# A change to a kernel

A Trainium2 kernel in Tile for eight cores. Each change is traced through the code before it is run; then its result is given, and at the end why.

## The inputs

From the reference program:

~~~python
kernel_name = 'mk_perceiver_d1_seqx_r2_522e7c'
~~~

The reference program's inputs, by name, type and shape, before any split over the cores:

~~~text
x: bfloat16 [1, 256, 512]
ctx_1024: bfloat16 [1, 25088, 512]
L0_xattn_Wq: bfloat16 [512, 512]
L0_xattn_Wk: bfloat16 [512, 512]
L0_xattn_Wv: bfloat16 [512, 512]
L0_xattn_gq: bfloat16 [32]
L0_xattn_bq: bfloat16 [32]
L0_xattn_gk: bfloat16 [32]
L0_xattn_bk: bfloat16 [32]
L0_xattn_Wp: bfloat16 [512, 512]
L0_xattn_bp: bfloat16 [512]
L0_attn_qkv_w: bfloat16 [512, 1536]
L0_attn_qkv_b: bfloat16 [1536]
L0_attn_out_w: bfloat16 [512, 512]
L0_attn_out_b: bfloat16 [512]
L0_ffn_ln_g: bfloat16 [512]
L0_ffn_ln_b: bfloat16 [512]
L0_ffn_router_w: bfloat16 [512, 8]
L0_ffn_up_W: bfloat16 [8, 512, 2048]
L0_ffn_up_b: bfloat16 [8, 2048]
L0_ffn_down_W: bfloat16 [8, 2048, 512]
L0_ffn_down_b: bfloat16 [8, 512]
L0_ffn_spec0_W: bfloat16 [2, 2048, 2048]
L0_ffn_spec0_b: bfloat16 [2, 2048]
L0_ffn_ln0_g: bfloat16 [2, 2048]
L0_ffn_ln0_b: bfloat16 [2, 2048]
L0_ffn_spec1a_W: bfloat16 [2, 2048, 1024]
L0_ffn_spec1a_b: bfloat16 [2, 1024]
L0_ffn_spec1b_W: bfloat16 [2, 1024, 2048]
L0_ffn_spec1b_b: bfloat16 [2, 2048]
L0_ffn_ln1_g: bfloat16 [2, 2048]
L0_ffn_ln1_b: bfloat16 [2, 2048]
L0_ffn_spec2_W: bfloat16 [2, 2048, 2048]
L0_ffn_spec2_b: bfloat16 [2, 2048]
~~~

## The kernel

This version passes the check below. Parts that the changes do not touch are left out, as marked.

~~~python
from contextlib import ExitStack
import ml_dtypes
import numpy as np
import concourse.bass as bass
from concourse import mybir
BF = mybir.dt.bfloat16
F32 = mybir.dt.float32
I32 = mybir.dt.int32
ACT = mybir.ActivationFunctionType
OP = mybir.AluOpType
ALL = ("core_a", "core_b", "hbm")
GRP = [list(range(8))]
AX = mybir.AxisListType.X
def input_shard_spec():
    p = "L0_ffn_"
    s = {"ctx_1024": (None, ALL, None)}
    s[p + "up_W"] = (None, None, ALL)
    s[p + "up_b"] = (None, ALL)
    s[p + "down_W"] = (None, ALL, None)
    for n in ("spec0_W", "spec1a_W", "spec1b_W", "spec2_W"):
        s[p + n] = (None, None, ALL)
    for n in ("spec0_b", "ln0_g", "ln0_b", "spec1a_b", "spec1b_b", "ln1_g", "ln1_b", "spec2_b"):
        s[p + n] = (None, ALL)
    return s
def kernel(tc, ins, outs):
    nc = tc.nc
    V, S, P, G, D = nc.vector, nc.scalar, nc.tensor, nc.gpsimd, nc.sync
# ... lines 28 to 35 left out
    tri = np.tile((np.arange(32)[:, None] <= np.arange(32)[None, :]).astype(np.float32), (4, 1))
    msk = np.broadcast_to((np.arange(8)[None, :] < np.arange(8)[:, None]).astype(np.float32)[:, None, :], (8, 128, 8)).copy()
    cst = np.concatenate([np.eye(128, dtype=np.float32), cen, tri], 1).astype(ml_dtypes.bfloat16)
    cst_d = nc.inline_tensor(cst, name="cst_c")
# ... lines 40 to 42 left out
    with es:
        W = es.enter_context(tc.sbuf_pool(name="persist", bufs=1))
        def T(shape, dt=BF, name=None):
            return W.tile(shape, dt, name=name)
        def rsqrt(pool, xin, yout, shape, iters, tag, flat=False):
            y = pool.tile(shape, F32, name=tag + "_y", tag=tag + "_y")
            t = pool.tile(shape, F32, name=tag + "_t", tag=tag + "_t")
            fl = (lambda a: a.rearrange("p a b -> p (a b)")) if flat else (lambda a: a)
            xin, yout, y, t = fl(xin), fl(yout), fl(y[:]), fl(t[:])
            V.tensor_scalar(y.bitcast(I32), xin.bitcast(I32), -0.5, float(0x5F3759DF), OP.mult, OP.add)
            for i in range(iters):
                V.scalar_tensor_tensor(t, y, -0.5, y, OP.mult, OP.mult)
                V.tensor_mul(t, t, xin)
                V.scalar_tensor_tensor(yout if i == iters - 1 else y, t, 1.5, y, OP.add, OP.mult)
        wpT = T([128, 4, 512], name="wpT")
        warm = T([128, 512], name="warm")
# ... lines 59 to 75 left out
        ones5 = T([128, 128], name="ones5")
        mw = {n: T([128, 8 if n in ("up", "down") else 2, k, w], name=n) for n, k, w in
              (("up", 4, 256), ("spec1a", 16, 128), ("spec0", 16, 256), ("spec1b", 8, 256), ("spec2", 16, 256), ("down", 2, 512))}
        R = {}
        es.enter_context(tc.manual_schedule(engines={mybir.EngineType.PE, mybir.EngineType.DVE, mybir.EngineType.Pool,
                                                     mybir.EngineType.Activation, mybir.EngineType.SP}))
        st1 = ExitStack()
        A = st1.enter_context(tc.sbuf_pool(name="s1", bufs=1))
        wkv = A.tile([128, 4, 2, 512], BF, name="wkv")
        qT = [A.tile([128, 2, 256], BF, name="qT%d" % j) for j in range(2)]
        PS = st1.enter_context(tc.psum_pool(name="ps1", bufs=1))
        mtn = iter(range(1000))
        def mt(bank, dt=F32, name="mt"):
            return PS.tile([128, 512] if dt == F32 else [128, 4, 128], dt, name="%s%d" % (name, mtn.__next__()), offset=2048 * bank)
        a0 = ExitStack()
        A0 = a0.enter_context(tc.sbuf_pool(name="s0", bufs=1))
        xn_ = A0.tile([128, 2, 512], BF, name="xnat")
        wk_n = [A0.tile([128, 2, 512], BF, name="wk_n"), mw["down"][:, 0]]
        wq_n = [A0.tile([128, 2, 512], BF, name="wq_n"), mw["down"][:, 1]]
        gr = A0.tile([4, 4, 32], BF, name="gr")
        rows = A.tile([80, 128], BF, name="rows")
        cT = [A.tile([128, 4, 512], BF, name="cT%d" % c, tag="cT%d" % c) for c in range(6)]
        cTs = A.tile([128, 4, 128], BF, name="cTs")
# ... lines 99 to 103 left out
        def load_chunk(c):
            D.dma_start_transpose(out=cT[c][:], in_=ctx[0, 512 * c:512 * c + 512])
        D.dma_start(out=xn_[:], in_=x[0].rearrange("(t p) c -> p t c", p=128))
        S.dma_start(out=cstt[:], in_=cst_d[:])
        def load_qk(j):
            for t, n in ((wq_n, "Wq"), (wk_n, "Wk")):
                D.dma_start(out=t[j] if j else t[j][:], in_=xa(n)[256 * j:256 * j + 256].rearrange("(o p) c -> p o c", p=128))
        def load_v(j):
            D.dma_start_transpose(out=wkv[:, :, j, 256:], in_=xa("Wv")[j * 256:j * 256 + 256])
# ... lines 113 to 125 left out
        wqT = A.tile([128, 4, 512], BF, name="wqT")
        xlT = A.tile([128, 4, 256], BF, name="xlT")
        def prep_w(nat, dst, bank, j, k, evac):
            ps = mt(bank)
            for c in range(2):
                for o in range(2):
                    P.matmul(ps[:, c * 256 + o * 128:c * 256 + o * 128 + 128], lhsT=nat[j][:, o, (2 * k + c) * 128:(2 * k + c) * 128 + 128],
                             rhs=cent, start=c == 0 and o == 0, stop=True, skip_group_check=True)
            evac(dst[:, 2 * k:2 * k + 2], ps[:].rearrange("p (c n) -> p c n", c=2))
        def wq_dst(j):
            return wqT[:, :, 256 * j:256 * j + 256]
        def wk_dst(j):
            return wkv[:, :, j, :256]
        xst = A0.tile([128, 2, 6], F32, name="xst")
        xmv = A0.tile([128, 2, 2], F32, name="xmv")
        xln = A0.tile([128, 2, 512], BF, name="xln")
# ... lines 142 to 147 left out
        ps = [mt(4 + t, BF) for t in range(2)]
# ... lines 149 to 152 left out
        for k in range(2):
            prep_w(wq_n, wq_dst(0), k, 0, k, S.copy)
        for i in range(1):
            P.matmul(wps[:], lhsT=warm[:, :128], rhs=warm[:], start=True, stop=True)
        ss4 = A0.tile([128, 3, 16], F32, name="ss4")
        sq4 = A0.tile([128, 3, 512], BF, name="sq4")
        r4 = A0.tile([128, 3, 16], F32, name="r4")
        n4 = [(A if i == 2 else A0).tile([128, 512], BF, name="n4_%d" % i) for i in range(3)]
        def cTile(u):
            p, t = divmod(u, 25)
            return cTs[:] if t == 24 else cT[t // 4][:, :, (t % 4) * 128:(t % 4) * 128 + 128]
        def kv_mm(ps, u):
            for c in range(4):
                for g in range(4):
                    P.matmul(ps[32 * g:32 * g + 32], lhsT=cTile(u)[:, c, 32 * g:32 * g + 32], rhs=wkv[:, c, u // 25],
                             start=c == 0, stop=c == 3, tile_position=(0, 32 * g), skip_group_check=True)
        def q_mm(ps, j):
            for t in range(2):
                for c in range(4):
                    P.matmul(ps[:, t * 256:t * 256 + 256], lhsT=xlT[:, c, t * 128:t * 128 + 128], rhs=wqT[:, c, 256 * j:256 * j + 256],
                             start=c == 0 and t == 0, stop=c == 3, skip_group_check=True)
        def half_mm(ps, a, o):
            for u in (a, a + 1):
                for c in range(4):
                    P.matmul(ps[:, (u - a) * 256:(u - a) * 256 + 256], lhsT=cTile(u)[:, c], rhs=wkv[:, c, 0, o:o + 256],
                             start=c == 0 and u == a, stop=c == 3, skip_group_check=True)
        kvt = {}
        def kv_tile(a):
            kvt[a] = A.tile([128, 2, 512], BF, name="kv%d" % a, tag="kv", bufs=8)
            return kvt[a]
        kh_t = {}
        def khtile(a):
            kh_t[a] = A.tile([128, 4, 128], BF, name="kh%d" % a, tag="kh", bufs=5)
            return kh_t[a]
        h32 = lambda a: a.rearrange("p (h d) -> p h d", d=32)
        prep_w(wk_n, wk_dst(0), 6, 0, 0, V.tensor_copy)
        prep_w(wk_n, wk_dst(0), 2, 0, 1, S.copy)
        gps = mt(7, BF, "gps")
        P.transpose(gps[:, 0, :4], gr[:].rearrange("a b d -> a (b d)"), ident[:4, :4])
# ... lines 192 to 194 left out
        xve = A.tile([128, 2], F32, name="xve")
# ... lines 196 to 202 left out
        def kv_step(u, bank=7, e=None):
            if u % 2 == 0:
                kv_tile(u)
            ps = mt(bank)
            kv_mm(ps, u)
            (e or V.tensor_copy)(kvt[u - u % 2][:, u % 2], ps[:])
        def red4(i):
            V.tensor_reduce(out=ss4[:, i], in_=sq4[:, i].rearrange("p (h d) -> p h d", d=32), axis=AX, op=OP.add)
        def newton(x_, y_, u_, o_):
            ops = [lambda: V.tensor_scalar(y_.bitcast(I32), x_.bitcast(I32), -0.5, float(0x5F3759DF), OP.mult, OP.add)]
            for i in range(2):
                ops += [lambda: V.scalar_tensor_tensor(u_, y_, -0.5, y_, OP.mult, OP.mult),
                        lambda: V.tensor_mul(u_, u_, x_),
                        lambda i=i: V.scalar_tensor_tensor(o_ if i else y_, u_, 1.5, y_, OP.add, OP.mult)]
            return ops
        def mul4(i, t):
            c = slice(256 * t, 256 * t + 256)
            V.tensor_tensor(out=h32(n4[i][:, c]), in0=h32(p4[i][:, c]), in1=r4[:, i, 8 * t:8 * t + 8].unsqueeze(2).to_broadcast([128, 8, 32]), op=OP.mult)
        def tr4(i, bank):
            ps = mt(bank, BF)
            for j in range(4):
                P.transpose(ps[:, j], n4[i][:, j * 128:j * 128 + 128], ident)
            return ps
        fl = lambda a: a.rearrange("p a b -> p (a b)")
        red4(0)
        for t in range(2):
            S.activation(r4[:, 0, 8 * t:8 * t + 8], ss4[:, 0, 8 * t:8 * t + 8], ACT.Abs_reciprocal_sqrt, bias=xve[:, t:t + 1], scale=1 / 32)
        red4(1)
        S.activation(r4[:, 1], ss4[:, 1], ACT.Abs_reciprocal_sqrt, bias=eps[:, 0:1], scale=1 / 32)
        S.activation(sq4[:, 2], p4[2][:], ACT.Square)
        S.activation(dum[:], r4[0:1, 1, 0:1], ACT.Sigmoid)
        pv0 = mt(5)
        half_mm(pv0, 0, 256)
        for t in range(2):
            mul4(0, t)
        ps = tr4(0, 3)
        S.activation(qT[0][:].rearrange("p j (t q) -> p t j q", t=2), ps[:].rearrange("p (t j) q -> p t j q", t=2), ACT.Identity,
                     bias=gqs[:, 1:2], scale=gqs[:, 0:1])
        for t in range(2):
            mul4(1, t)
        ps = tr4(1, 2)
        red4(2)
        V.tensor_scalar(khtile(0)[:], ps[:], gk, bk, OP.mult, OP.add)
        S.copy(kv_tile(0)[:, :, 256:], pv0[:].rearrange("p (u n) -> p u n", u=2))
        kv_tile(2)
        kv_step(4, 7, S.copy)
        V.tensor_scalar(ss4[:, 2], ss4[:, 2], 1 / 32, 1e-5, OP.mult, OP.add)
        y4, u4 = [A0.tile([128, 16], F32, name=n) for n in ("y4", "u4")]
        for o in newton(ss4[:, 2], y4[:], u4[:], r4[:, 2]):
            o()
        kv_step(5, 6)
        for t in range(2):
            mul4(2, t)
        a0.close()
        A1 = st1.enter_context(tc.sbuf_pool(name="s1b", bufs=1, reuse_waits="tile"))
        sq_t, ss_t, rs_t, kr_t = {}, {}, {}, {}
        def k_sq(a, e=None):
            sq_t[a] = A1.tile([128, 2, 256], BF, name="sq%d" % a, tag="sq", bufs=2)
            (e or G.tensor_mul)(sq_t[a][:], kvt[a][:, :, :256], kvt[a][:, :, :256])
        def k_red(a):
            s_ = a // 4
            if a % 4 == 0:
                ss_t[s_] = A1.tile([128, 3, 16], F32, name="ss%d" % s_, tag="ss", bufs=2)
                if a == 48:
                    V.memset(ss_t[s_][:], 32.0)
            V.tensor_reduce(out=ss_t[s_][:, (a // 2) % 2], in_=sq_t[a][:].rearrange("p u (h d) -> p (u h) d", d=32), axis=AX, op=OP.add)
        def newton_ops(s_):
            rs_t[s_] = A1.tile([128, 3, 16], BF, name="rs%d" % s_, tag="rs", bufs=3)
            y = A1.tile([128, 48], F32, name="ny", tag="ny", bufs=2)
            w = A1.tile([128, 48], F32, name="nu", tag="nu", bufs=2)
            n = 2
            x_ = fl(ss_t[s_][:, :2])
            return [lambda: V.tensor_scalar(x_, x_, 1 / 32, 1e-5, OP.mult, OP.add)] + newton(
                fl(ss_t[s_][:, :n]), y[:, :16 * n], w[:, :16 * n], fl(rs_t[s_][:, :n]))
        def norm(src, r, name, dma=True, eng=G):
            kn = A1.tile([128, 2, 256], BF, name="kn" + name, tag="kn", bufs=3)
            r = r[:].rearrange("p (u h) -> p u h", u=2)
            for u in range(2):
                eng.tensor_tensor(out=h32(kn[:, u]), in0=h32(src[:, u, :256]), in1=r[:, u].unsqueeze(2).to_broadcast([128, 8, 32]), op=OP.mult)
            if not dma:
                return kn
            kr = A1.tile([128, 4, 128], BF, name="kr" + name, tag="kr", bufs=3)
            D.dma_start_transpose(out=kr[:], in_=kn[:].rearrange("p u n -> p (u n)"))
            return kr
        def k_norm(a, eng=G):
            kr_t[a] = norm(kvt[a], rs_t[a // 4][:, (a // 2) % 2], str(a), a != 4, eng)
        def k_pe(a, bank):
            ps = mt(bank, BF)
            for j in range(4):
                P.transpose(ps[:, j], kr_t[a][:, j // 2, (j % 2) * 128:(j % 2) * 128 + 128], ident)
            kr_t[a] = ps
        def k_fin(a):
            V.tensor_scalar(khtile(a)[:], kr_t[a][:], gk, bk, OP.mult, OP.add)
        ats, ot = {}, {}
        xi = [0]
        def s_row(u):
            kh = kh_t[u - u % 2]
            X = []
            for _ in range(2):
                X.append(PS.tile([128, 2, 512], F32, name="sp%d" % xi[0], offset=4096 * (xi[0] % 3)))
                xi[0] += 1
            for jj in range(2):
                for g in range(4):
                    r = slice(32 * g, 32 * g + 32)
                    P.matmul(X[g // 2][:, g % 2, jj * 256:jj * 256 + 256], lhsT=kh[r, 2 * (u % 2) + jj], rhs=qT[u // 25][r, jj],
                             start=True, stop=True, tile_position=(32 * g, 0))
            if u in (4, 5):
                at = ats[u] = mw["spec2"][:, u - 4, :8].rearrange("p (k a) n -> p k (a n)", a=2)
            else:
                at = ats[u] = A1.tile([128, 4, 512], BF, name="at%d" % u, tag="at", bufs=6)
            for i in range(2):
                S.activation(at[:, 2 * i:2 * i + 2], X[i][:], ACT.Sigmoid)
        def av(u):
            jp, t = divmod(u, 25)
            if t == 0:
                ot[jp] = PS.tile([128, 2, 256], F32, name="OT%d" % jp, offset=6 * 2048)
            vv = kvt[u - u % 2]
            for jj, g in [(jj, 2 * gg + g) for gg in range(2) for jj in range(2) for g in range(2)] if u == 49 else [(jj, g) for jj in range(2) for g in range(4)]:
                P.matmul(ot[jp][32 * g:32 * g + 32, jj], lhsT=vv[:, u % 2, 256 + (4 * jj + g) * 32:256 + (4 * jj + g) * 32 + 32],
                         rhs=ats[u][:, g, jj * 256:jj * 256 + 256], start=t == 0 and jj == 0, stop=t == 24,
                         tile_position=(0, 32 * g), skip_group_check=True)
            if t == 24:
                (S.copy if jp else V.tensor_copy)(osb[:, :, 2 * jp:2 * jp + 2].rearrange("p s j q -> p j s q"), ot[jp][:].rearrange("p j (s q) -> p j s q", s=8))
        def load_rest():
            n = 0
            yield lambda: D.dma_start(out=xown[:], in_=x[0, bass.ds(pid * 32, 32), :])
            for key, ap in (("bp", xa("bp").rearrange("(a p) -> a p", p=128)),
                            ("ob", la("out_b").rearrange("(a p) -> a p", p=128)),
                            ("lng", f("ln_g").rearrange("(a p) -> a p", p=128)),
                            ("lnb", f("ln_b").rearrange("(a p) -> a p", p=128)),
                            *[(k, f(k).rearrange("e (i p) -> (e i) p", p=128)) for k in
                              ("up_b", "spec0_b", "ln0_g", "ln0_b", "spec1a_b", "spec1b_b", "ln1_g", "ln1_b", "spec2_b")]):
                m = ap.shape[0]
                yield lambda n=n, m=m, ap=ap: D.dma_start(out=rows[n:n + m], in_=ap)
                R[key] = n
                n += m
            R["n"] = n
            yield lambda: D.dma_start(out=mask[:], in_=msk_d[bass.ds(pid, 1)].rearrange("a p r -> (a p) r"))
            yield lambda: D.dma_start(out=idf[:], in_=idf_d[:])
            yield lambda: D.dma_start(out=rw[:], in_=f("router_w").rearrange("(c p) e -> p c e", p=128))
        def load_big():
            for h in range(2):
                yield lambda h=h: D.dma_start_transpose(out=wpT[:, :, 256 * h:256 * h + 256], in_=xa("Wp")[256 * h:256 * h + 256])
            for h in range(4):
                yield lambda h=h: D.dma_start(out=qkvw[:, h], in_=la("qkv_w")[128 * h:128 * h + 128])
            for j in range(4):
                yield lambda j=j: D.dma_start(out=outw[32 * j:32 * j + 32], in_=la("out_w")[128 * j:128 * j + 128].rearrange("(g d) n -> d g n", g=4))
            for e in (1, 5, 0, 4, 2, 6, 3, 7):
                yield lambda e=e: D.dma_start(out=mw["up"][:, e], in_=f("up_W")[e].rearrange("(c p) n -> p c n", p=128))
            for n, h in (("spec1a", 2), ("spec0", 4), ("spec1b", 2), ("spec2", 4)):
                k = mw[n].shape[2] // h
                for e in range(2):
                    for i in range(h):
                        yield lambda n=n, e=e, i=i, k=k: D.dma_start(out=mw[n][:, e, i * k:i * k + k], in_=f(n + "_W")[e, i * k * 128:(i + 1) * k * 128].rearrange("(k p) n -> p k n", p=128))
            for e in (3, 7, 2, 0, 4, 6, 1, 5):
                yield lambda e=e: D.dma_start(out=mw["down"][:, e], in_=f("down_W")[e].rearrange("(i p) n -> p i n", p=128))
        loads, bigs = list(load_rest()), list(load_big())
        def next_load(q):
            if q:
                q.pop(0)()
        load_chunk(3)
        for o in loads:
            o()
        qk1 = A.tile([128, 2, 256], BF, name="qk1")
        nops = {}
        def newt(s_, i, j):
            if s_ not in nops:
                nops[s_] = newton_ops(s_)
            for o in nops[s_][i:j]:
                o()
        def early(h):
            m = h % 4
            if m == 3 and 7 <= h < 49:
                k_fin(h + 1)
            elif m == 0 and 8 <= h < 48:
                k_fin(h + 2)
            elif h == 5:
                k_fin(6)
            if h == 24:
                V.tensor_scalar(qT[1][:].rearrange("p j (t q) -> p t j q", t=2), R["q1"][:].rearrange("p (t j) q -> p t j q", t=2),
                                gqs[:, 0:1], gqs[:, 1:2], OP.mult, OP.add)
        def late(h):
            m, s_ = h % 4, h // 4 + 1
            if h == 1:
                newt(1, 0, 4)
            elif m == 2 and 2 < h < 44:
                k_red(h + 6)
            elif m == 3 and s_ <= 11:
                if 3 < h < 43:
                    k_red(h + 7)
                if h > 3:
                    newt(s_ + 1, 0, 3)
            elif m == 0 and 4 <= h <= 44:
                newt(s_, 3, 8)
                k_norm(4 * s_)
                if 4 * s_ + 2 < 50:
                    k_norm(4 * s_ + 2)
            elif h == 9:
                G.tensor_mul(sqq, qk1[:], qk1[:])
            elif h == 13:
                V.tensor_reduce(out=ssq[:], in_=sqq.rearrange("p u (h d) -> p (u h) d", d=32), axis=AX, op=OP.add)
                for t in range(2):
                    V.tensor_scalar(ssq[:, 8 * t:8 * t + 8], ssq[:, 8 * t:8 * t + 8], 1 / 32, xve[:, t:t + 1], OP.mult, OP.add)
            elif h in (17, 21):
                for o in nq1[:4] if h == 17 else nq1[4:]:
                    o()
                if h == 21:
                    R["q1"] = norm(qk1, rsq, "q1")
        sqq = mw["spec2"][:, 0, 8:10]
        ssq, yq, uq = [A.tile([128, 16], F32, name=n) for n in ("ssq", "yq", "uq")]
        rsq = A.tile([128, 16], BF, name="rsq")
        nq1 = newton(ssq[:], yq[:], uq[:], rsq[:])
        rsum = W.tile([128, 2, 4], F32, name="rsum")
        rmean = W.tile([128, 2, 4], BF, name="rmean")
        xTc = W.tile([128, 4, 32], F32, name="xTc")
        obc = W.tile([128, 4], F32, name="obc")
        mx = W.tile([128, 32], F32, name="mx")
        def centre_weights(k, w):
            for c in range(4):
                yield lambda c=c: V.tensor_reduce(out=rsum[:, k, c:c + 1], in_=w[:, c], axis=AX, op=OP.add)
            yield lambda: V.tensor_scalar(rsum[:, k], rsum[:, k], 1 / 512, None, OP.mult)
            yield lambda: V.tensor_copy(rmean[:, k], rsum[:, k])
            for c in range(4):
                yield lambda c=c: V.tensor_scalar(w[:, c], w[:, c], rsum[:, k, c:c + 1], None, OP.subtract)
        def col(k, i=0, m=1):
            return cols[:, R[k] + i:R[k] + i + m]
        def own_rows():
            n = R["n"]
            ps = mt(7, BF, "rowps")
            P.transpose(ps[:, 0, :n], rows[:n], ident[:n, :n])
            V.tensor_copy(cols[:, :n], ps[:, 0, :n])
        def own_x():
            ps = mt(7, BF, "xops")
            for c in range(4):
                P.transpose(ps[:, c, :32], xown[:, c * 128:c * 128 + 128], ident[:32, :32])
            V.tensor_tensor(out=xTp[:], in0=ps[:, :, :32], in1=col("bp", 0, 4).unsqueeze(2).to_broadcast([128, 4, 32]), op=OP.add)
            V.tensor_copy(xb[:, :4], xTp[:])
            V.tensor_copy(xb[:, 4, :4], col("ob", 0, 4))
        def own_mean():
            ps = mt(7, F32, "xmean")
            for c in range(4):
                P.matmul(ps[:, :32], lhsT=ones5[:], rhs=xb[:, c], start=c == 0, stop=c == 3)
            for c in range(4):
                P.matmul(ps[:, 32:33], lhsT=ones5[:], rhs=xb[:, 4, c:c + 1], start=False, stop=c == 3, skip_group_check=True)
            V.tensor_copy(mo[:], ps[:, 32:33])
            V.tensor_tensor(out=xTc[:], in0=xTp[:], in1=ps[:, :32].unsqueeze(1).to_broadcast([128, 4, 32]), op=OP.subtract)
            V.tensor_scalar(mx[:], ps[:, :32], mo[:], None, OP.add)
            V.tensor_scalar(obc[:], col("ob", 0, 4), mo[:], None, OP.subtract)
        xb = A.tile([128, 5, 32], BF, name="xb")
        mo = A.tile([128, 1], F32, name="mo")
        prep = [o for k, w in enumerate((wpT, outw)) for o in centre_weights(k, w)]
        for h in range(50):
            if h not in (5, 6, 7):
                s_row(h)
            for a in {7: (0, 1), 8: (2, 3), 9: (4,), 46: (41, 42), 47: (43, 44), 48: (45, 46), 49: (47,)}.get(h, (h - 5,) if h >= 10 else ()):
                av(a)
            early(h)
            u = h + 9
            if h == 0:
                kv_step(6)
                k_sq(4)
                ps = tr4(2, 6)
                V.tensor_scalar(khtile(2)[:], ps[:], gk, bk, OP.mult, OP.add)
                k_red(4)
            elif h == 1:
                kv_step(7)
                k_sq(6, V.tensor_mul)
                kv_step(8, 6, S.copy)
                k_red(6)
            elif h == 2:
                kv_step(9)
                prep_w(wk_n, wk_dst(1), 6, 1, 0, S.copy)
                newt(1, 4, 8)
                k_norm(4, V)
                k_norm(6)
                k_sq(8, V.tensor_mul)
            elif h == 3:
                kv_tile(10)
                ps = mt(7)
                kv_mm(ps, 10)
                prep_w(wk_n, wk_dst(1), 6, 1, 1, S.copy)
                k_pe(4, 5)
                k_fin(4)
                V.tensor_copy(kvt[10][:, 0], ps[:])
                k_red(8)
            elif h == 4:
                kv_step(11)
                s_row(5)
                ps = mt(6)
                half_mm(ps, 2, 256)
                k_sq(10, V.tensor_mul)
                k_red(10)
                newt(2, 0, 3)
                V.tensor_copy(kvt[2][:, :, 256:], ps[:].rearrange("p (u n) -> p u n", u=2))
                kv_step(12)
            elif h == 5:
                s_row(6)
                kv_step(13)
                prep_w(wq_n, wq_dst(1), 6, 1, 0, V.tensor_copy)
                k_sq(12)
                kv_step(14)
                prep_w(wq_n, wq_dst(1), 6, 1, 1, S.copy)
            elif h == 6:
                s_row(7)
                kv_step(15)
                ps = mt(6)
                q_mm(ps, 1)
                S.copy(qk1[:].rearrange("p t n -> p (t n)"), ps[:])
                k_sq(14)
            elif u < 50:
                kv_step(u)
                if u % 2 or u == 49:
                    k_sq(u - 1)
            late(h)
            if h == 5:
                load_v(1)
            if h in (3, 6):
                load_chunk(4 + h // 6)
            if h == 9:
                D.dma_start_transpose(out=cTs[:, :, :64], in_=ctx[0, 3072:3136])
            if h >= 5 and h not in (6, 9):
                for _ in range(2 if h > 42 else (1, 2, 1, 1)[h % 4] if h > 15 else (0, 2, 1, 1)[h % 4]):
                    next_load(bigs)
            if h > 41:
                if h < 45:
                    (own_rows, own_x, own_mean)[h - 42]()
                else:
                    for _ in range(5):
                        if prep:
                            prep.pop(0)()
        while bigs:
            next_load(bigs)
        for u in (48, 49):
            av(u)
        st1.close()
        def bcast(pairs, kind):
            with tc.collective(replica_groups=GRP, shared_outs=[d for d, _, _ in pairs], sems=1) as cc:
                (r,) = cc.sems
                tot = 0
                for d, s, pat in pairs:
                    kw = dict(sizes=pat[1]) if pat[1] else {}
                    kw[kind] = pat[0]
                    tot += cc.remote_dma_broadcast_einops(d, s, remote_sem=r, **kw)
                cc.wait_inc(r, tot, acquire=[d for d, _, _ in pairs])
        AG = ("R p f -> S p R f", None)
        A2A = ("R p S f -> S p R f", None)
        W2 = es.enter_context(tc.sbuf_pool(name="late", bufs=1, reuse_waits="tile"))
        dnb = W2.tile([8, 512], BF, name="dnb")
        D.dma_start(out=dnb[:], in_=f("down_b")[:])
        PX = es.enter_context(tc.psum_pool(name="ps2", bufs=1, reuse_waits="tile"))
        C = es.enter_context(tc.sbuf_pool(name="s2r", bufs=1, reuse_waits="tile"))
        s2 = ExitStack()
        B = s2.enter_context(tc.sbuf_pool(name="s2", bufs=1, reuse_waits="tile"))
        qb = B.tile([1, 1536], BF, name="qb")
        D.dma_start(out=qb[:], in_=la("qkv_b").rearrange("(a c) -> a c", a=1))
        pn = iter(range(1000))
        def pt(name, bank, shape=(128, 4, 32), dt=F32):
            return PX.tile(list(shape), dt, name="%s_%d" % (name, next(pn)), offset=2048 * bank)
        def dummies(n, bank=7):
            ps = pt("wps", bank, (128, 512))
            for _ in range(n):
                P.matmul(ps[:], lhsT=warm[:, :128], rhs=warm[:], start=True, stop=True)
        bcast([(oall[:], osb[:].rearrange("p s j q -> p s (j q)"), A2A)], "rearrange")
        dummies(4)
        ps = pt("osum", 0)
        for r in range(8):
            P.matmul(ps[:].rearrange("p j q -> p (j q)"), lhsT=ident, rhs=oall[:, r], start=r == 0, stop=r == 7)
        oT = B.tile([128, 4, 32], BF, name="oT")
        V.tensor_copy(oT[:], ps[:])
        def proj(w, n, src, name, off=0, bank=2):
            ps = pt(name, bank, (128, n, 32))
            for o in range(n):
                for c in range(4):
                    P.matmul(ps[:, o], lhsT=w[:, c, off + o * 128:off + o * 128 + 128], rhs=src[:, c],
                             start=o == 0 and c == 0, stop=c == 3, skip_group_check=True)
            return ps
        def bc4(a):
            return a.unsqueeze(1).to_broadcast([128, 4, 32])
        def cb(k, i=0, m=4):
            return col(k, i, m).unsqueeze(2).to_broadcast([128, m, 32])
        def variance(d, name):
            q = B.tile([128, 4, 32], BF, name=name + "q")
            V.tensor_mul(q[:], d[:], d[:])
            ps = pt(name + "v", 1, (128, 32))
            for c in range(4):
                P.matmul(ps[:], lhsT=ones5[:], rhs=q[:, c], start=c == 0, stop=c == 3)
            return ps
        def mean_of(k, src):
            ps = pt("pm", 0, (128, 32))
            for c in range(4):
                P.matmul(ps[:], lhsT=rmean[:, k, c:c + 1].to_broadcast([128, 128]), rhs=src[:, c], start=c == 0, stop=c == 3)
            return ps
        ps = proj(wpT, 4, oT, "wp")
        pm1 = mean_of(0, oT)
        d1 = B.tile([128, 4, 32], F32, name="d1")
        V.tensor_tensor(out=d1[:], in0=ps[:], in1=xTc[:], op=OP.add)
        v1 = variance(d1, "l1")
        r1 = B.tile([128, 32], F32, name="r1")
        S.activation(r1[:], v1[:], ACT.Abs_reciprocal_sqrt, bias=eps[:, 0:1])
        mt1 = C.tile([128, 32], F32, name="mt1")
        V.tensor_tensor(out=mt1[:], in0=pm1[:], in1=mx[:], op=OP.add)
        pk = [pt("pk", b, (128, 128)) for b in (2, 0)]
        pv, pq = pt("pv", 3, (128, 128)), pt("pq", 1)
        def tok_bias(ps, off):
            for j in range(4):
                P.matmul(ps[32 * j:32 * j + 32], lhsT=ones[:1, :32], rhs=qb[:, off + j * 128:off + j * 128 + 128], start=True, stop=False,
                         tile_position=(0, 32 * j), skip_group_check=True)
        def tok_proj(ps, off):
            for c in range(4):
                for j in range(4):
                    P.matmul(ps[32 * j:32 * j + 32], lhsT=xl[:, c], rhs=qkvw[:, c, off + j * 128:off + j * 128 + 128], start=False, stop=c == 3,
                             tile_position=(0, 32 * j), skip_group_check=True)
        def feat_proj(ps, off):
            for j in range(4):
                P.matmul(ps[:, j], lhsT=qb[:, off + j * 128:off + j * 128 + 128], rhs=ones[:1, :32], start=j == 0, stop=False, skip_group_check=True)
            for j in range(4):
                for c in range(4):
                    P.matmul(ps[:, j], lhsT=qkvw[:, c, off + j * 128:off + j * 128 + 128], rhs=xl[:, c], start=False, stop=c == 3, skip_group_check=True)
        for ps, off in ((pk[0], 512), (pk[1], 512), (pv, 1024)):
            tok_bias(ps, off)
        xl = B.tile([128, 4, 32], BF, name="xl")
        V.tensor_tensor(out=xl[:], in0=d1[:], in1=bc4(r1[:]), op=OP.mult)
        d1o = C.tile([128, 4, 32], F32, name="d1o")
        G.tensor_tensor(out=d1o[:], in0=d1[:], in1=obc[:].unsqueeze(2).to_broadcast([128, 4, 32]), op=OP.add)
        va = B.tile([128, 4, 33], BF, name="va")
        G.memset(va[:, :, 32:], 1.0)
        def elu1(pe, pr, name):
            f = (lambda a: a) if len(pe.shape) == 2 else (lambda a: a.rearrange("p a b -> p (a b)"))
            ze = B.tile([128, 128], F32, name="ze" + name)
            zr = B.tile([128, 128], F32, name="zr" + name)
            o = B.tile([128, 128], BF, name="e" + name)
            S.activation(ze[:], f(pe[:]), ACT.Exp)
            V.tensor_scalar(zr[:], f(pr[:]), 0.0, None, OP.max)
            V.scalar_tensor_tensor(o[:], ze[:], 1.0, zr[:], OP.min, OP.add)
            return o
# ... lines 638 to 640 left out
        tok_proj(pv, 1024)
        S.copy(va[:, :, :32], pv[:].rearrange("p (g d) -> p g d", d=32))
        sp = pt("st", 4, (128, 4, 512))
        for i in range(4):
# ... lines 645 to 648 left out
        ks = B.tile([128, 4, 33], BF, name="ks")
        V.tensor_copy(ks[:], sp[:, :, :33])
        kva = B.tile([128, 8, 4, 33], BF, name="kva")
# ... lines 652 to 657 left out
        qm = [B.tile([128, 4, 128], BF, name="qm%d" % i) for i in range(2)]
# ... lines 659 to 667 left out
        scs = B.tile([128, 4, 32], BF, name="scs")
        V.tensor_tensor(out=scs[:], in0=dg[:, :, :32], in1=trit.unsqueeze(1).to_broadcast([128, 4, 32]), op=OP.mult)
# ... lines 670 to 681 left out
        ads = B.tile([128, 4, 33], F32, name="ads")
        V.tensor_copy(ads[:], ad[:])
        V.tensor_scalar(ads[:, :, 32:], ads[:, :, 32:], 1e-6, None, OP.add)
        at_ = B.tile([128, 4, 33], F32, name="at_")
        V.tensor_tensor(out=at_[:], in0=av_[:, :, :33], in1=ads[:], op=OP.add)
        nr = B.tile([128, 4, 1], F32, name="nr")
        V.reciprocal(nr[:], at_[:, :, 32:])
        ao = B.tile([128, 4, 32], BF, name="ao")
        V.tensor_tensor(out=ao[:], in0=at_[:, :, :32], in1=nr[:].to_broadcast([128, 4, 32]), op=OP.mult)
        aT = B.tile([128, 4, 32], BF, name="aT")
        V.transpose(aT[:].rearrange("p j q -> p (j q)"), ao[:].rearrange("p j q -> p (j q)"))
        ps = proj(outw, 4, aT, "ow")
        pm2 = mean_of(1, aT)
        d2 = C.tile([128, 4, 32], F32, name="d2")
        V.tensor_tensor(out=d2[:], in0=ps[:], in1=d1o[:], op=OP.add)
        v2 = variance(d2, "l2")
        d2g = B.tile([128, 4, 32], F32, name="d2g")
        V.tensor_tensor(out=d2g[:], in0=d2[:], in1=cb("lng"), op=OP.mult)
        dummies(4, 3)
        r2 = C.tile([128, 2, 32], F32, name="r2")
# ... lines 702 to 704 left out
        nxf = B.tile([128, 4, 32], F32, name="nxf")
        V.tensor_tensor(out=nxf[:], in0=d2g[:], in1=bc4(r2[:, 0]), op=OP.mult)
        nx = C.tile([128, 4, 32], BF, name="nx")
        V.tensor_tensor(out=nx[:], in0=nxf[:], in1=cb("lnb"), op=OP.add)
        nxa = W2.tile([128, 8, 4, 32], BF, name="nxa")
        bcast([(nxa[:].rearrange("p r j q -> p r (j q)"), nx[:].rearrange("p j q -> p (j q)"), AG)], "repeat")
        hid = C.tile([128, 4, 32], F32, name="hid")
        xh = C.tile([128, 4, 32], F32, name="xh")
        G.tensor_tensor(out=hid[:], in0=d2[:], in1=bc4(r2[:, 1]), op=OP.mult)
        V.tensor_tensor(out=mt1[:], in0=mt1[:], in1=pm2[:], op=OP.add)
# ... lines 715 to 720 left out
        lgs = C.tile([32, 8], F32, name="lgs")
        V.tensor_copy(lgs[:], lg[:])
        m8 = C.tile([32, 8], F32, name="m8")
        V.max(out=m8[:], in_=lgs[:])
        mid = C.tile([32, 1], F32, name="mid")
        V.tensor_tensor(out=mid[:], in0=m8[:, 0:1], in1=m8[:, 1:2], op=OP.add)
        wm = C.tile([32, 8], F32, name="wm")
        V.tensor_scalar(wm[:], lgs[:], m8[:, 1:2], None, OP.is_ge)
        V.tensor_scalar(mid[:], mid[:], -0.5, None, OP.mult)
        ld = C.tile([32, 8], F32, name="ld")
        S.activation(ld[:], lgs[:], ACT.Tanh, bias=mid[:])
        V.tensor_scalar(ld[:], ld[:], 0.5, 0.5, OP.mult, OP.add)
        wt = C.tile([32, 8], BF, name="wt")
        V.tensor_tensor(out=wt[:], in0=wm[:], in1=ld[:], op=OP.mult)
        wb = C.tile([128, 256], BF, name="wb")
        wB = W2.tile([128, 8, 8, 32], BF, name="wB")
        wT = W2.tile([8, 32], BF, name="wT")
        xhT = W2.tile([128, 128], F32, name="xhT")
        yall = [W2.tile([128, 8, 64], BF, name="yall%d" % h) for h in range(2)]
        fa = [W2.tile([128, 8, 128], BF, name="fa%d" % h) for h in range(2)]
        def spread_weights():
            ps = pt("wb", 1, (128, 8, 32))
            for e in range(8):
                P.matmul(ps[:, e], lhsT=wt[:, e:e + 1].to_broadcast([32, 128]), rhs=ident[:32, :32], start=True, stop=True,
                         skip_group_check=True)
            V.tensor_copy(wb[:], ps[:].rearrange("p e q -> p (e q)"))
            ps = pt("wtp", 0, (8, 32), BF)
            P.transpose(ps[:], wt[:], ident[:32, :32])
            V.tensor_copy(wT[:], ps[:])
        def residual():
            ps = pt("xht", 3, (128, 128))
            for c in range(4):
                P.matmul(ps[32 * c:32 * c + 32], lhsT=xh[:, c], rhs=idf[:], start=True, stop=True, tile_position=(0, 32 * c),
                         skip_group_check=True)
            V.tensor_copy(xhT[:], ps[:])
        s2.close()
        B = es.enter_context(tc.sbuf_pool(name="s3", bufs=1, reuse_waits="tile"))
        yp = [pt("yp", 4 + h, (128, 2, 256)) for h in range(2)]
        rot = {"z": [(6, 7, 2), 0], "m": [(0, 1), 0]}
        def fz(name, shape=(128, 2, 256), tag="z"):
            r = rot[tag]
            r[1] += 1
            return pt(name, r[0][r[1] % len(r[0])], shape)
        Hs = {e: B.tile([128, 8, 2, 256], BF, name="H%d" % e) for e in (1, 5, 0, 4, 2, 6)}
        T1 = {e: B.tile([128, 8, 256], BF, name="T1_%d" % e) for e in (1, 5)}
        SA = {p: B.tile([128, 8, 8], F32, name="SA%d" % p) for p in (0, 1)}
# ... lines 767 to 775 left out
        def send(k, src, kw={"repeat": AG[0]}):
            inc = cc.remote_dma_broadcast_einops(dst[k], src, remote_sem=sem[k], **kw)
            cc.wait_inc(sem[k], inc, acquire=[dst[k]])
        h1, hw_ = {}, {}
        def up(e):
            ps = fz("up")
            for i in range(2):
                for c in range(4):
                    P.matmul(ps[:, i], lhsT=mw["up"][:, e, c, i * 128:i * 128 + 128], rhs=nxa[:, :, c, :],
                             start=i == 0 and c == 0, stop=c == 3, skip_group_check=True)
            h1[e] = B.tile([128, 2, 256], BF, name="h1_%d" % e, **(dict(tag="h2", bufs=3) if e in (3, 7) else dict(tag="h1", bufs=4)))
            for i in range(2):
                S.activation(h1[e][:, i], ps[:, i], ACT.Gelu, bias=col("up_b", 2 * e + i))
        def weigh(e, h2, eng=V):
            hw_[e] = B.tile([128, 2, 256], BF, name="hw%d" % e, tag="hw", bufs=4)
            for i in range(2):
                eng.tensor_tensor(out=hw_[e][:, i].rearrange("p (r q) -> p r q", r=8), in0=h2[:, i].rearrange("p (r q) -> p r q", r=8),
                                in1=wB[:, :, e], op=OP.mult)
        ydone = [0]
        def down(e, halves=(0, 1)):
            ydone[0] += 1
            for o in [2 * h + k for h in halves for k in range(2)]:
                for i in range(2):
                    P.matmul(yp[o // 2][:, o % 2], lhsT=mw["down"][:, e, i, o * 128:o * 128 + 128], rhs=hw_[e][:, i],
                             start=ydone[0] == 1 and i == 0 and o % 2 == 0, stop=ydone[0] >= 9 and i == 1, skip_group_check=True)
        def spec(w, src, nk, mid=lambda: None):
            ps = fz("sp")
            for i in range(2):
                for k in range(nk):
                    P.matmul(ps[:, i], lhsT=w[:, k, i * 128:i * 128 + 128], rhs=src(k), start=i == 0 and k == 0, stop=k == nk - 1,
                             skip_group_check=True)
                if i == 0:
                    mid()
            return ps
        zz = {}
        on2 = B.tile([128, 1], BF, name="on2")
        G.memset(on2[:], 1 / 2048)
        st = {p: B.tile([128, 2, 4], F32, name="st%d" % p) for p in (0, 1)}
        def z_evac(e, ps, b):
            z = zz[e] = B.tile([128, 2, 256], BF, name="zz%d" % e, tag="zz", bufs=4)
            q = B.tile([128, 2, 256], BF, name="zq%d" % e, tag="zq", bufs=2)
            for i in range(2):
                S.activation(z[:, i], ps[:, i], ACT.Identity, bias=col(*b(i)))
            V.tensor_mul(q[:], z[:], z[:])
            return z, q
        def stats(zq, p, n):
            ps = fz("st", (128, 2, 2), tag="m")
            for k in range(2):
                for t in range(2):
                    for i in range(2):
                        P.matmul(ps[:, k, t:t + 1], lhsT=zq[k][:, i, t * 128:t * 128 + 128], rhs=on2[:],
                                 start=t == 0 and k == 0 and i == 0, stop=i == 1, skip_group_check=True)
            S.copy(st[p][:, n], ps[:].rearrange("p k t -> p (k t)"))
        def ln_coef(p):
            r = B.tile([128, 8], F32, name="r%d" % p)
            vr = B.tile([128, 4], F32, name="vr%d" % p)
            ab = B.tile([128, 2, 4], F32, name="ab%d" % p)
            y = B.tile([128, 4], F32, name="ly%d" % p)
            u = B.tile([128, 4], F32, name="lu%d" % p)
            hl = B.tile([128, 2, 8], BF, name="hl%d" % p)
# ... lines 836 to 847 left out
        def ln_bcast(hl, n):
            ps = fz("lb", (128, 2, 2, 128), tag="m")
            for k in range(2):
                for t in range(2):
                    for v in range(2):
                        i = k * 4 + n * 2 + t
                        P.matmul(ps[:, k, t], lhsT=hl[:, v, i:i + 1].to_broadcast([128, 128]), rhs=ident,
                                 start=k == 0 and t == 0 and v == 0, stop=v == 1, skip_group_check=True)
            return ps
        def ln_apply(e, ps, ops=()):
            zh = B.tile([128, 2, 256], BF, name="zh%d" % e, tag="zh", bufs=2)
            tm = B.tile([128, 2, 256], F32, name="tm%d" % e, tag="tm", bufs=2)
            bb = lambda k: ps[:, k].rearrange("p t q -> p (t q)")
            ops = list(ops)
            for k in range(4):
                i = k % 2
                if k < 2:
                    V.tensor_tensor(out=tm[:, i], in0=zz[e][:, i], in1=bb(0), op=OP.mult)
                else:
                    V.tensor_tensor(out=zh[:, i], in0=tm[:, i], in1=bb(1), op=OP.subtract)
                for o in ops[k:k + 1] if k < 3 else ops[3:]:
                    o()
            return zh
        def h2_tile(e):
            return B.tile([128, 2, 256], BF, name="h2_%d" % e, tag="h2", bufs=3)
        fl3 = lambda a: a[:].rearrange("p i q -> p (i q)")
        H_ = lambda e: (lambda k: Hs[e][:, k // 2, k % 2])
        t1 = {}
        def s1a(n, e):
            ps = fz("s1a", (128, 256))
            for k in range(16):
                P.matmul(ps[:], lhsT=mw["spec1a"][:, n, k], rhs=Hs[e][:, k // 2, k % 2], start=k == 0, stop=k == 15)
            t1[e] = B.tile([128, 256], BF, name="t1_%d" % e)
            S.activation(t1[e][:], ps[:], ACT.Gelu, bias=col("spec1a_b", n))
            send(("T", e), t1[e][:])
        def act2(e, ps, b, g=None, eng=V):
            h = h2_tile(e)
            for i in range(2):
                S.activation(h[:, i], ps[:, i], ACT.Gelu, bias=col(*b(i)), scale=col(*g(i)) if g else 1.0)
            weigh(e, h, eng)
        up(1)
        send(("H", 1), fl3(h1[1]))
# ... lines 890 to 907 left out
        send(("H", 6), fl3(h1[6]))
        down(3)
        down(7)
        z0 = z_evac(0, spec(mw["spec0"][:, 0], H_(0), 16), lambda i: ("spec0_b", i))
        p4_ = spec(mw["spec0"][:, 1], H_(4), 16, lambda: stats(z0, 0, 0))
        z4 = z_evac(4, p4_, lambda i: ("spec0_b", 2 + i))
        p1_ = spec(mw["spec1b"][:, 0], lambda k: T1[1][:, k], 8)
        stats(z4, 0, 1)
        send(("S", 0), st[0][:].rearrange("p n k -> p (n k)"))
        z1 = z_evac(1, p1_, lambda i: ("spec1b_b", i))
        p5_ = spec(mw["spec1b"][:, 1], lambda k: T1[5][:, k], 8)
        stats(z1, 1, 0)
        z5 = z_evac(5, p5_, lambda i: ("spec1b_b", 2 + i))
# ... lines 921 to 924 left out
        def mid5():
            stats(z5, 1, 1)
            send(("S", 1), st[1][:].rearrange("p n k -> p (n k)"))
        p2_ = spec(mw["spec2"][:, 0], H_(2), 16, mid5)
        act2(2, p2_, lambda i: ("spec2_b", i), eng=G)
        lb = {0: ln_bcast(hl0, 0), 4: ln_bcast(hl0, 1)}
        p6_ = spec(mw["spec2"][:, 1], H_(6), 16)
        for n, e in enumerate((0, 4)):
            zh = ln_apply(e, lb[e], c1[:7] if n == 0 else c1[7:])
            act2(e, zh, lambda i: ("ln0_b", 2 * n + i), lambda i: ("ln0_g", 2 * n + i))
        act2(6, p6_, lambda i: ("spec2_b", 2 + i))
        lb = {1: ln_bcast(hl1, 0), 5: ln_bcast(hl1, 1)}
        for e in (2, 0, 4, 6):
            down(e)
        for n, e in enumerate((1, 5)):
            zh = ln_apply(e, lb[e])
# ... lines 941 to 948 left out
        ysb = [B.tile([128, 2, 256], BF, name="ysb%d" % h, tag="zq", bufs=2) for h in range(2)]
        down(1)
        ydone[0] = 8
        for h in range(2):
            down(5, (h,))
            S.copy(ysb[h][:].rearrange("p a b -> p (a b)").rearrange("p (s j q) -> p j s q", s=8, j=2), yp[h][:].rearrange("p j (s q) -> p j s q", s=8))
            send(("y", h), ysb[h][:].rearrange("p a b -> p (a b)").rearrange("p (s f) -> p s f", s=8), {"rearrange": A2A[0]})
        dummies(2, 3)
        fo = [B.tile([128, 128], BF, name="fo%d" % h) for h in range(2)]
# ... lines 958 to 966 left out
        for o in range(4):
            (D if o % 2 else S).dma_start(out=od[o], in_=fa[o // 2][32 * o:32 * o + 32])
        ces.close()
~~~

## The check

Each version is built for the chip and then run in the instruction-level simulator with its race detector on. The run must end, and the outputs must be finite and agree with the reference within bounds. A version can fail by a data race, a semaphore race, a deadlock, NaN or inf, wrong values, a read of memory that it has not written, or a refusal by the build. The simulator fills memory that was never written with NaN and refuses most reads of bytes that still belong to an earlier tile. Tile gives a tile its slot at its first write; tiles of one tag take their slots in the order in which the code first writes them, while other ready work may be reordered; a deadlock over slots is found when the kernel is built.

## Change 1, to the kernel above

~~~diff
--- before.py
+++ after.py
@@ -285,7 +285,7 @@
             D.dma_start_transpose(out=kr[:], in_=kn[:].rearrange("p u n -> p (u n)"))
             return kr
         def k_norm(a, eng=G):
-            kr_t[a] = norm(kvt[a], rs_t[a // 4][:, (a // 2) % 2], str(a), a != 4, eng)
+            kr_t[a] = norm(kvt[a], rs_t[a // 4][:, (a // 2) % 2], str(a), a not in (4, 8), eng)
         def k_pe(a, bank):
             ps = mt(bank, BF)
             for j in range(4):
@@ -306,8 +306,8 @@
                     r = slice(32 * g, 32 * g + 32)
                     P.matmul(X[g // 2][:, g % 2, jj * 256:jj * 256 + 256], lhsT=kh[r, 2 * (u % 2) + jj], rhs=qT[u // 25][r, jj],
                              start=True, stop=True, tile_position=(32 * g, 0))
-            if u in (4, 5):
-                at = ats[u] = mw["spec2"][:, u - 4, :8].rearrange("p (k a) n -> p k (a n)", a=2)
+            if 4 <= u < 8:
+                at = ats[u] = mw["spec2"][:, u % 2, 8 * (u // 6):8 * (u // 6) + 8].rearrange("p (k a) n -> p k (a n)", a=2)
             else:
                 at = ats[u] = A1.tile([128, 4, 512], BF, name="at%d" % u, tag="at", bufs=6)
             for i in range(2):
@@ -372,12 +372,8 @@
                 o()
         def early(h):
             m = h % 4
-            if m == 3 and 7 <= h < 49:
-                k_fin(h + 1)
-            elif m == 0 and 8 <= h < 48:
+            if m == 0 and 8 <= h < 48:
                 k_fin(h + 2)
-            elif h == 5:
-                k_fin(6)
             if h == 24:
                 V.tensor_scalar(qT[1][:].rearrange("p j (t q) -> p t j q", t=2), R["q1"][:].rearrange("p (t j) q -> p t j q", t=2),
                                 gqs[:, 0:1], gqs[:, 1:2], OP.mult, OP.add)
@@ -387,12 +383,16 @@
                 newt(1, 0, 4)
             elif m == 2 and 2 < h < 44:
                 k_red(h + 6)
+                if h > 6:
+                    k_fin(h + 2)
+            elif h == 46:
+                k_fin(48)
             elif m == 3 and s_ <= 11:
                 if 3 < h < 43:
                     k_red(h + 7)
                 if h > 3:
                     newt(s_ + 1, 0, 3)
-            elif m == 0 and 4 <= h <= 44:
+            elif m == 0 and 8 <= h <= 44:
                 newt(s_, 3, 8)
                 k_norm(4 * s_)
                 if 4 * s_ + 2 < 50:
@@ -408,7 +408,7 @@
                     o()
                 if h == 21:
                     R["q1"] = norm(qk1, rsq, "q1")
-        sqq = mw["spec2"][:, 0, 8:10]
+        sqq = mw["down"][:, 2, 0].rearrange("p (u n) -> p u n", u=2)
         ssq, yq, uq = [A.tile([128, 16], F32, name=n) for n in ("ssq", "yq", "uq")]
         rsq = A.tile([128, 16], BF, name="rsq")
         nq1 = newton(ssq[:], yq[:], uq[:], rsq[:])
@@ -452,10 +452,12 @@
         mo = A.tile([128, 1], F32, name="mo")
         prep = [o for k, w in enumerate((wpT, outw)) for o in centre_weights(k, w)]
         for h in range(50):
-            if h not in (5, 6, 7):
+            if h < 5:
                 s_row(h)
-            for a in {7: (0, 1), 8: (2, 3), 9: (4,), 46: (41, 42), 47: (43, 44), 48: (45, 46), 49: (47,)}.get(h, (h - 5,) if h >= 10 else ()):
+            for a in {7: (0, 1), 8: (2, 3), 9: (4,), 45: (40, 41), 46: (42, 43), 47: (44, 45), 48: (46,), 49: (47,)}.get(h, (h - 5,) if h >= 10 else ()):
                 av(a)
+            if 8 <= h < 49:
+                s_row(h + 1)
             early(h)
             u = h + 9
             if h == 0:
@@ -490,25 +492,32 @@
                 s_row(5)
                 ps = mt(6)
                 half_mm(ps, 2, 256)
+                S.copy(kvt[2][:, :, 256:], ps[:].rearrange("p (u n) -> p u n", u=2))
                 k_sq(10, V.tensor_mul)
                 k_red(10)
-                newt(2, 0, 3)
-                V.tensor_copy(kvt[2][:, :, 256:], ps[:].rearrange("p (u n) -> p u n", u=2))
+                k_fin(6)
+                newt(2, 0, 4)
                 kv_step(12)
+                newt(2, 4, 8)
+                k_norm(8, V)
+                k_norm(10)
             elif h == 5:
                 s_row(6)
                 kv_step(13)
+                k_pe(8, 3)
+                k_fin(8)
+                k_sq(12)
                 prep_w(wq_n, wq_dst(1), 6, 1, 0, V.tensor_copy)
-                k_sq(12)
+                s_row(7)
                 kv_step(14)
-                prep_w(wq_n, wq_dst(1), 6, 1, 1, S.copy)
+                prep_w(wq_n, wq_dst(1), 6, 1, 1, V.tensor_copy)
             elif h == 6:
-                s_row(7)
                 kv_step(15)
+                k_sq(14)
+                s_row(8)
                 ps = mt(6)
                 q_mm(ps, 1)
                 S.copy(qk1[:].rearrange("p t n -> p (t n)"), ps[:])
-                k_sq(14)
             elif u < 50:
                 kv_step(u)
                 if u % 2 or u == 49:
~~~

### Trace

1. The hunks, in order.
 - `k_norm`: key tile 8 joins tile 4 in skipping the transposing DMA, so `kr_t[8]` is the `kn` tile itself (tag `kn`, 3 slots).
 - `s_row`: rows 4 to 7 put `at` in `mw["spec2"][:, u % 2, 8 * (u // 6):...]`; the other rows use tag `at`, 6 slots.
 - `early`: the `m == 3` branch and the `h == 5` branch go; `m == 0` keeps `k_fin(h + 2)`. The `h == 24` write of `qT[1]` stays.
 - `late`: `m == 2` gains `k_fin(h + 2)` for h > 6, and 46 gains `k_fin(48)`; the `m == 0` branch starts at 8.
 - `sqq`: moves to `mw["down"][:, 2, 0]`.
 - Main loop head: `s_row(h)` only for h < 5; a new av map; `s_row(h + 1)` for 8 <= h < 49, placed before `early(h)`.
 - Bodies h = 4, 5, 6: `k_fin(6)`, newton 2, norms 8 and 10, `k_pe(8, 3)`, `k_fin(8)`, rows 7 and 8 moved; some evacuations change engine.

2. Is each row issued once? Rows 0 to 4 come at h = 0 to 4, row 5 in body 4, rows 6 and 7 in body 5, row 8 in body 6, none at 7, and rows 9 to 49 at h = 8 to 48. That is fifty rows, in order, so `xi` keeps its meaning: row u takes pairs 2u%3 and (2u+1)%3.

3. Does `k_pe(8, 3)` collide with a row? Row 6 uses indices 12 and 13, banks 0-1 and 2-3. The transpose into bank 3 is a new tile at that offset, so it waits for row 6's sigmoid. Row 7 uses indices 14 and 15, banks 4-5 and 0-1. Row 8 uses 16 and 17, banks 2-3 and 4-5, after `k_fin(8)` in body 5 has read bank 3. Tile orders these by the tiles' accesses.

4. Does `at` storage hold? Rows 4 and 5 give 4//6 = 0, blocks 0:8 at index 0 and 1; rows 6 and 7 give blocks 8:16. Eight blocks of 256 make [4, 512]; the four regions are disjoint. Tag `at` then gets 0, 1, 2, 3, 8, 9; row 10 (h = 9) takes row 0's slot, read by `av(0)` at h = 7. Row 14 (h = 13) takes row 8's, whose `av(8)` stands just before it at h = 13. Row 46 (h = 45) takes row 40's, and `av(40)` is in the new entry for 45. No slot cycle. The av map covers 40/41, 42/43, 44/45, 46, 47, and then 48 and 49 after the loop: nothing is skipped.

5. `sqq`: [128, 512] splits into u = 2, n = 256, the shape of `qk1`. It is written by Pool at h = 9, an SBUF operand, and reduced at h = 13; `down_W[2]` is loaded near the end of `bigs`, and Tile orders that write after the read. Closed.

6. Newton and norms of set 2: `k_red(8)` in body 3 and `k_red(10)` in body 4 precede `newt(2, 0, 4)`, and `newt(2, 4, 8)` precedes `k_norm(8, V)`. The list has 8 operations (1 + 7), so 0:4 and 4:8 cover it. `late(4)` no longer repeats the work, as its branch starts at 8. Tags: `kn` runs 4, 6, 8, 10; 10 takes 4's slot, read by `k_pe(4, 5)` in body 3. `kr` runs 6, 10, 12, 14; 14 takes 6's slot, read by `k_fin(6)` in body 4. Around q1: `kr` 24, 26, q1, 28, 30, 32; 30 takes 26's slot (read in `early(24)`), 32 takes q1's (also `early(24)`).

7. Are the `kh` tiles ready before their rows, now that rows run one step earlier? Row 8 in body 6: `k_fin(8)` in body 5. Row 10 at h = 9: `early(8)`. Row 12 at h = 11: `late(10)`. Row 14 at h = 13: `early(12)`. Row 44 at h = 43: `late(42)`. Row 46 at h = 45: `early(44)`. Row 48 at h = 47: `late(46)`, the new branch. With 5 slots, kh(10) takes kh(0)'s, read by rows 0 and 1. This closes for every even u.

8. The other operand of a row is `rhs=qT[u // 25][r, jj]`. Is `qT[1]` ready for row 25? Row 25 gives 25 // 25 = 1. Before the change, h = 24 issued row 24 (with `qT[0]`), then `early(24)` wrote `qT[1]`, and row 25 came at h = 25. Now at h = 24 the lines run `av(19)`, then `s_row(25)`, then `early(24)`. Inside `early`, `if h == 24: V.tensor_scalar(qT[1]...)` is the only printed write of `qT[1]`, taking its source from `R["q1"]`, which is made at h = 21.

9. Could something else fill `qT[1]` earlier? The tile comes from `A.tile([128, 2, 256], BF, name="qT%d" % j)`. The printed write of `qT[0]` is the `ACT.Identity` activation. `qT[1]` needs the second query projection, `q_mm(ps, 1)` in body 6, whose result goes to `qk1`, then `norm` at h = 21, then `early(24)`. The left-out setup precedes that projection and so cannot supply its value.

10. Could Tile turn the order round? Tile derives dependencies from the traced order: a read traced before a write becomes write-after-read, so Vector's write would wait for the sixteen-partition-group matmuls of row 25, not the reverse. The engines are also under `manual_schedule`, which holds PE to the code's order. Correction to the wording: row 25 has 2 × 4 = 8 matmuls, every one with `qT[1]` as moving operand. All eight read it before any write, with no schedule that avoids it.

11. How does that show? The tile has no earlier write, so its bytes were never written, or belong to nothing of this tile. The read is refused as such, or returns the NaN fill, which the sigmoid would pass into `at` and `av(25)`. The first event is the read itself.

12. Remaining places, briefly. The V evacuation of `prep_w(wq_n, ..., 1)` reads fp32 PSUM and writes bf16 SBUF, legal for VectorE. `half_mm` into bank 6 is drained by ScalarE before later `mt(6)` tiles, and `OT0` first takes bank 6 at h = 7, after `q_mm`'s copy. kv(16) at h = 7 takes kv(0)'s slot after `av(0)` and `av(1)`. None of these fails.

13. Weighing: slot order, banks and key tiles close, and no build-time cycle was found. The fault is certain: at h = 24 row 25 reads `qT[1]` ahead of its one write. The forecast is a read of memory never written, with NaN on the way as the second way it could be reported.

Verdict before the run: it reads memory that it has not written, or goes out of bounds (chance of passing: 3 in 100).

### Result

The version read memory that it had not written, or went out of bounds.

~~~text
concourse.bass_interp.WorkerFailure: Worker process crashed during simulation: 1 (exit code 1), 2 (exit code 1), 3 (exit code 1), 4 (exit code 1), 5 (exit code 1), 6 (exit code 1), 7 (exit code 1), 8 (exit code 1)
Worker 1 raised RuntimeError: Attempt to read data for sbuf tensor qT1_131 (id: 33) accessed memory that's uninitialized
(The other workers' errors are in this exception's `raised`, and on stderr.)
~~~

## Trying a fix

Step 8 found it. `qT1_131` in the message is the tile `qT[1]`; its `_131` and id 33 are tool numbering. All eight workers crash because `s_row(25)` now precedes `early(24)` at h = 24. The write must move before that row, while still following `R["q1"]` at h = 21.

~~~diff
--- before.py
+++ after.py
@@ -375,5 +375,5 @@
             if m == 0 and 8 <= h < 48:
                 k_fin(h + 2)
-            if h == 24:
+            if h == 23:
                 V.tensor_scalar(qT[1][:].rearrange("p j (t q) -> p t j q", t=2), R["q1"][:].rearrange("p (t j) q -> p t j q", t=2),
                                 gqs[:, 0:1], gqs[:, 1:2], OP.mult, OP.add)
~~~

`early(23)` writes `qT[1]` after `late(21)` made its source and one iteration before `s_row(25)`; row 24 still reads `qT[0]`. Vector may wait for the q1 transpose sooner, but that transpose depends on nothing later. The `kr` slot of q1 is only released earlier. Key tiles, `at` slots and banks recount cleanly, so the remaining risk is a second fault in the moved rows that the crash hid. Chance of passing: 90 in 100.

The patched version passed the check.

The run confirms that writing `qT[1]` in `early(23)` clears the refusal and that no second fault lay behind it in the simulator; the patched version was not run on a chip. The patch cures the fault and keeps the whole change. It gives up one trip of slack between the q1 transpose, issued in `late(21)`, and Vector's read of it. By the code's order, `late(22)` or `late(23)` would also serve (not run).

## Why change 1 failed

Tile builds its dependencies from the order in which the accesses are traced: a read traced before the tile's first write has no producer to wait for, and the later write can only be held behind it. In the kernel before the change, `s_row(25)` came at h = 25, after `early(24)`.

The result on a chip would be wrong too (not run): by the code's order, row 25 would compute its scores from whatever bytes the slot held.

The trace in hindsight. The forecast was right. Step 8 decided it, and step 10 rightly corrected its matmul count to 8 (2 × 4). The wording that it corrected, "sixteen-partition-group matmuls", does not give the group size either: each matmul takes `slice(32 * g, 32 * g + 32)`, 32 partitions. Step 9 leaned partly on left-out setup, arguing that it could not supply the value; the result settles that the bytes read had no earlier write. It also settles step 11's doubt: the read was refused as uninitialized, before any NaN was reported.

To carry over. When a software-pipelined loop issues a consumer one trip earlier, check every operand of it, including one that switches tile at an index such as `u // 25`, and find each one-off producer that sits at a fixed trip number. Where the consumer's first read would now be traced before such a producer's write, put the write ahead of that read; a producer that still comes first can stay.
